# A change to a kernel

A Trainium2 kernel in raw Bass. Each change is traced through the code before it is run; then its result is given, and at the end why.

## The inputs

From the reference program:

~~~python
kernel_name = 'mk_perceiver_d4_seqx_r8_8bc615'
~~~

The reference program's inputs, by name, type and shape:

~~~text
x: float32 [64, 32, 128]
ctx_1024: float32 [64, 257, 128]
mask_BxSxS2_bk1: bool [64, 32, 257]
mask_Bx1xSxS2_bf1: bool [64, 1, 32, 257]
L0_xattn_W_Q: float32 [1024, 128]
L0_xattn_b_Q: float32 [1024]
L0_xattn_W_K: float32 [1024, 128]
L0_xattn_b_K: float32 [1024]
L0_xattn_W_V: float32 [1024, 128]
L0_xattn_b_V: float32 [1024]
L0_xattn_W_out: float32 [128, 1024]
L0_xattn_b_out: float32 [128]
L0_attn_Wq: float32 [128, 1024]
L0_attn_bq: float32 [1024]
L0_attn_Wk: float32 [128, 1024]
L0_attn_bk: float32 [1024]
L0_attn_Wv: float32 [128, 1024]
L0_attn_bv: float32 [1024]
L0_attn_Wo: float32 [1024, 128]
L0_attn_bo: float32 [128]
L0_attn_W1: float32 [128, 512]
L0_attn_b1: float32 [512]
L0_attn_W2: float32 [512, 128]
L0_attn_b2: float32 [128]
L0_attn_g1: float32 [128]
L0_attn_be1: float32 [128]
L0_attn_g2: float32 [128]
L0_attn_be2: float32 [128]
L0_ffn_k0: bool [256, 512]
L0_ffn_k1: bool [512, 512]
L0_ffn_k2: bool [512, 128]
L0_ffn_s0: float32 []
L0_ffn_s1: float32 []
L0_ffn_s2: float32 []
L1_xattn_Wq: float32 [128, 128]
L1_xattn_bq: float32 [128]
L1_xattn_Wk: float32 [128, 128]
L1_xattn_bk: float32 [128]
L1_xattn_Wv: float32 [128, 128]
L1_xattn_bv: float32 [128]
L1_xattn_Wo: float32 [128, 128]
L1_xattn_bo: float32 [128]
L1_attn_norm_w: float32 [128]
L1_attn_norm_b: float32 [128]
L1_attn_qkv_w: float32 [384, 128]
L1_attn_qkv_b: float32 [384]
L1_attn_proj_w: float32 [128, 128]
L1_attn_proj_b: float32 [128]
L1_ffn_Wg: float32 [8, 128, 128]
L1_ffn_Wu: float32 [8, 128, 128]
L1_ffn_Wd: float32 [8, 128, 128]
L1_ffn_Wr: float32 [128, 8]
L1_ffn_temperature: float32 [1]
L2_xattn_Wq: float32 [32, 128]
L2_xattn_bq: float32 [32]
L2_xattn_Wk: float32 [32, 128]
L2_xattn_bk: float32 [32]
L2_xattn_Wv: float32 [128, 128]
L2_xattn_bv: float32 [128]
L2_attn_Wq: float32 [128, 128]
L2_attn_bq: float32 [128]
L2_attn_Wkv_down: float32 [128, 32]
L2_attn_bkv_down: float32 [32]
L2_attn_Wkv_up: float32 [32, 256]
L2_attn_bkv_up: float32 [256]
L2_attn_Wo: float32 [128, 128]
L2_attn_bo: float32 [128]
L2_ffn_Wc: float32 [128, 32, 4]
L2_ffn_bc: float32 [32, 4]
L2_ffn_W1: float32 [32, 4, 128, 32]
L2_ffn_b1: float32 [32, 4, 32]
L2_ffn_W2: float32 [32, 4, 128, 32]
L2_ffn_b2: float32 [32, 4, 128]
L3_xattn_Wq: float32 [128, 128]
L3_xattn_Wk: float32 [128, 8]
L3_xattn_Wv: float32 [128, 8]
L3_xattn_Wp: float32 [128, 128]
L3_xattn_bp: float32 [128]
L3_attn_in_proj_w: float32 [384, 128]
L3_attn_in_proj_b: float32 [384]
L3_attn_out_proj_w: float32 [128, 128]
L3_attn_out_proj_b: float32 [128]
L3_attn_Qp_w: float32 [64, 128]
L3_attn_Qp_b: float32 [64]
L3_attn_Kp_w: float32 [64, 128]
L3_attn_Kp_b: float32 [64]
L3_attn_Vp_w: float32 [128, 128]
L3_attn_Vp_b: float32 [128]
L3_attn_lam: float32 []
L3_attn_ff1_w: float32 [512, 128]
L3_attn_ff1_b: float32 [512]
L3_attn_ff2_w: float32 [128, 512]
L3_attn_ff2_b: float32 [128]
L3_attn_ln1_g: float32 [128]
L3_attn_ln1_b: float32 [128]
L3_attn_ln2_g: float32 [128]
L3_attn_ln2_b: float32 [128]
L3_ffn_gru_w_ih: float32 [3072, 128]
L3_ffn_gru_w_hh: float32 [3072, 1024]
L3_ffn_expr_w: float32 [1024, 128]
L3_ffn_ctx_w: float32 [1024, 128]
L3_ffn_ctx_b: float32 [1024]
L3_ffn_gate_w: float32 [8, 256, 128]
L3_ffn_up_w: float32 [8, 256, 128]
L3_ffn_down_w: float32 [8, 128, 256]
L3_ffn_shared_gate_w: float32 [256, 128]
L3_ffn_shared_up_w: float32 [256, 128]
L3_ffn_shared_down_w: float32 [128, 256]
~~~

## The kernel

This version passes the check below. Parts that the changes do not touch are left out, as marked.

~~~python
from contextlib import ExitStack
import numpy as np
import concourse.bass as bass
from concourse import mybir
F32 = mybir.dt.float32
BF16 = mybir.dt.bfloat16
U8 = mybir.dt.uint8
ALU = mybir.AluOpType
ACT = mybir.ActivationFunctionType
AX = mybir.AxisListType
P = 128
BATCH = 64
# ... lines 13 to 16 left out
BPT = P // SEQ
# ... lines 18 to 38 left out
    def __init__(self, prog, name, total, unit=1):
        self.prog, self.name, self.key, self.total, self.unit = prog, name, SHARED.get(name, name), total, unit
        self.sem, self.base = prog.counter(name, total * unit)
        self.count = 0
    def up(self):
        self.count += 1
        return self.sem
    def wait_ge(self, e, n):
        assert n <= self.total, (self.name, n, self.total)
        if n > 0 and self.prog.seen.get((id(e), self.key), 0) < self.base + n * self.unit:
            self.prog.seen[id(e), self.key] = self.base + n * self.unit
            e.wait_ge(self.sem, self.base + n * self.unit)
class Program:
    def __init__(self, nc, ctx, a):
# ... lines 53 to 55 left out
        self.X = self.fixed("X", [P, NTOK])
# ... lines 57 to 59 left out
        self.ones = self.fixed("ones", [P, P])
# ... lines 61 to 63 left out
        self.banks = ctx.enter_context(nc.psum_tensor("banks", [P, 8 * 512], F32))
        self.bank = [self.banks[:, 512 * n:512 * n + 512] for n in range(8)]
# ... lines 66 to 103 left out
    def fixed(self, name, shape, dt=F32):
# ... lines 105 to 113 left out
class Stage:
    TURN_BANKS = (0, 1, 2, 3)
    def __init__(self, prog, prefix):
        self.prog, self.nc, self.bank, self.index = prog, prog.nc, prog.bank, len(prog.stages)
# ... lines 118 to 123 left out
    def sb(self, name, shape, dt=F32):
        n = size_of(shape, dt)
        at = self.prog.low + self.used if self.left else self.prog.high - self.used - n
        self.used += n
        assert self.used <= self.prog.high - self.prog.low, (name, self.used)
        return self.prog.place(name, shape, dt, at)
    def sig(self, name, total, unit=1):
        return self.prog.tally(name, total, unit)
    def weight(self, name, shape, view, src, dt=F32):
# ... lines 133 to 145 left out
    def rows(self, name, src, dt=F32):
# ... lines 147 to 248 left out
class SoftmaxCrossAttention(Stage):
    UNITS, AHEAD, RING, G = 2 * BPT, 3, 4, 2 * P
    S_BANK, T_BANK, AV, X_BANK = 1, 5, 7, 0
    def __init__(self, prog, prefix, names, scale, mask, masked_to):
# ... lines 253 to 258 left out
        sb, sig = self.sb, self.sig
# ... lines 260 to 272 left out
        RING = self.RING
# ... lines 274 to 291 left out
        self.products_made, self.folded_bias, self.bias_ready = sig("bias_products", 1), sig("folded_bias", 2), sig("bias_ready", 2)
# ... lines 293 to 298 left out
        self.scored, self.nbias_ready, self.exped = sig("scored", 2 * UN), sig("nbias_ready", UN), sig("exped", 2 * UN)
# ... lines 300 to 311 left out
        p, bank = self.prog, self.bank
# ... lines 313 to 375 left out
    def fold(self, e, first, left, right, done, quarters):
        for q in quarters:
            for r in range(4):
                s = slice((4 * q + r) * P, (4 * q + r + 1) * P)
                for half in range(2):
                    rows = slice(64 * half, 64 * half + 64)
# ... lines 382 to 407 left out
    def turn_probs(self, e, g):
        z, v, G = g % 2, g % self.RING, self.G
# ... lines 410 to 416 left out
    def attend(self, e, g):
        b, z, G, av = (g % 8) // 2, g % 2, self.G, self.bank[self.AV]
# ... lines 419 to 436 left out
        bank = self.bank
# ... lines 438 to 491 left out
        bank = self.bank
# ... lines 493 to 650 left out
class HeadCrossAttention(Stage):
    X_BANK, T_BANK, AV, RING, PROBS, V_RING = 4, 5, 7, 4, 5, 6
    BIG = 2.0 ** 100
    def __init__(self, prog, prefix, mats, biases, scale, mask=None, masked_to=None):
        super().__init__(prog, prefix)
        a, w, sb, sig = prog.a, self.w, self.sb, self.sig
# ... lines 657 to 687 left out
        G = BATCH
# ... lines 689 to 697 left out
        self.scored, self.maxed, self.nbias_ready, self.exped = sig("scored", 4 * G), sig("maxed", G), sig("nbias_ready", G), sig("exped", G)
# ... lines 699 to 706 left out
        p, bank = self.prog, self.bank
# ... lines 708 to 775 left out
    def scores(self, e, g):
# ... lines 777 to 782 left out
        for r in range(4):
            rows = slice(32 * r, 32 * r + 32)
# ... lines 785 to 787 left out
        if masked:
            self.mask_mapped.wait_ge(e, t + 1)
            for n in range(2):
                for r in range(4):
                    rows = slice(32 * r, 32 * r + 32)
# ... lines 793 to 813 left out
    def turn_last(self, e, t):
        self.last_taken.wait_ge(e, BPT * (t + 1))
        self.take_x(e, self.diag_ready, t + 1)
        for c in range(4):
            rows = slice(32 * c, 32 * c + 32)
            i = e.matmul(self.bank[self.X_BANK][rows, 0:SEQ], self.p_last[t % 2][rows, :], self.prog.ident[rows, rows], start=True, stop=True,
                         tile_position=(32 * c, 32 * c))
# ... lines 821 to 834 left out
        bank = self.bank
# ... lines 836 to 872 left out
    def copy_keys_values(self, e, g):
# ... lines 874 to 882 left out
        e.copy(self.v[g % self.V_RING][:, :], x[:, 2 * P:4 * P]).then_inc(self.v_ready.up(), 1)
# ... lines 884 to 891 left out
    def copy_pT1(self, e, g):
        self.probs_turned.wait_ge(e, 2 * g + 2)
        self.attended.wait_ge(e, g - 1)
        e.copy(self.pT[1][g % 2][:, :], self.bank[self.T_BANK + 1][:, :]).then_inc(self.pT1_ready.up(), 1)
    def dve(self, e):
        p, bank = self.prog, self.bank
# ... lines 898 to 902 left out
        e.tensor_tensor(self.wo_heads[:, :].rearrange("p (h d) -> p h d", h=H), self.wo[:, :].unsqueeze(1).to_broadcast([P, H, P]),
                        self.head_mask[:, :].unsqueeze(2).to_broadcast([P, H, P]), ALU.mult).then_inc(self.wo_ready.up(), 1)
        p.constants_made.wait_ge(e, 1)
        e.tensor_reduce(self.of_batch[:, :], p.ident[:, :].rearrange("p (c z b r) -> p z b c r", c=4, z=2, b=BPT)[:, 0], AX.XY, ALU.add)
        for g in range(4):
# ... lines 908 to 911 left out
            if g == 1:
                self.take_last_values(e, 3)
                self.prep_pool.wait_ge(e, 1)
                e.tensor_tensor(self.wo4[:, :].rearrange("p (c d) -> p c d", c=4), self.wo[:, :].unsqueeze(1).to_broadcast([P, 4, P]),
                                self.of_group[:, :].unsqueeze(2).to_broadcast([P, 4, P]), ALU.mult).then_inc(self.wo_ready.up(), 1)
# ... lines 917 to 983 left out
    def spread_last(self, e, t):
        self.last_turned.wait_ge(e, t + 1)
        self.output_done.wait_ge(e, t)
        e.tensor_tensor(self.p_diag[:, :].rearrange("p (b q) -> p b q", b=BPT), self.bank[self.X_BANK][:, 0:SEQ].unsqueeze(1).to_broadcast([P, BPT, SEQ]),
                        self.of_batch[:, :].unsqueeze(2).to_broadcast([P, BPT, SEQ]), ALU.mult).then_inc(self.diag_ready.up(), 1)
# ... lines 989 to 1046 left out
    def spread_queries(self, e, t):
# ... lines 1048 to 1052 left out
        e.tensor_tensor(out, q, self.of_group[:, :].unsqueeze(1).unsqueeze(3).to_broadcast(wide), ALU.mult).then_inc(self.q_ready.up(), 1)
# ... lines 1054 to 1125 left out
class L0Attention(Stage):
# ... lines 1127 to 1131 left out
        w, sb, sig = self.w, self.sb, self.sig
        self.Wq, self.Wk, self.Wv, self.Wo = (self.rows(n, w[n]) for n in ("Wq", "Wk", "Wv", "Wo"))
        self.W1, self.W2 = self.rows("W1", w["W1"]), self.rows("W2", w["W2"])
# ... lines 1135 to 1217 left out
    def weights(self, e, r, u):
# ... lines 1219 to 1223 left out
        for q in range(4):
            for b in range(BPT):
                at = slice((4 * j + q) * R4 + s * P + b * SEQ, (4 * j + q) * R4 + s * P + (b + 1) * SEQ)
# ... lines 1227 to 1231 left out
    def apply(self, e, r, u):
# ... lines 1233 to 1236 left out
        for odd in range(2):
            self.o_ready.wait_ge(e, 16 * r + 2 * u - 2 + odd + 1)
            for q in range(4):
                h = 8 * j + 2 * q + odd
                for b in range(BPT):
                    own = slice(b * SEQ, (b + 1) * SEQ)
# ... lines 1243 to 1333 left out
    def take_turned(self, e, r, s, n):
        self.o_turned.wait_ge(e, 8 * r + 2 * s + n + 1)
        self.onto_mm.wait_ge(e, 4 * r + s - 1)
        e.copy(self.oT[s % 2][:, n * 512:(n + 1) * 512], self.turns_bank(s, n)[:, :]).then_inc(self.oT_ready.up(), 1)
# ... lines 1338 to 1350 left out
        bank = self.feature_bank(r, c, 1)
# ... lines 1352 to 1434 left out
    def within_batch(self, e, r, u):
        self.weight_mm.wait_ge(e, 8 * r + u + 1)
        self.apply_mm.wait_ge(e, 16 * r + 2 * (u - 1))
        e.tensor_copy(self.att[u % 2][:, :].rearrange("p (o q) -> p o q", o=2),
                      self.prog.banks[:, 4 * 512:6 * 512].rearrange("p (o q) -> p o q", o=2)[:, :, 0:P]).then_inc(self.att_ready.up(), 1)
    def over_sums(self, e, r, u):
        s, j, z = u // 2, u % 2, (u // 2) % 2
        views = [self.bank[6 + odd][:, 0:4 * 65].rearrange("p (h j) -> p h j", h=4) for odd in range(2)]
        at = lambda odd: slice(4 * (2 * j + odd), 4 * (2 * j + odd) + 4)
# ... lines 1444 to 1451 left out
        for odd in range(2):
            e.tensor_tensor(self.o_tok[z][:, :].rearrange("p (j r o d) -> p j o r d", j=2, r=4, o=2)[:, j, odd], views[odd][:, :, 0:self.DH],
                            rec[:, at(odd)].unsqueeze(2).to_broadcast([P, 4, self.DH]), ALU.mult).then_inc(self.o_ready.up(), 1)
    def add_y(self, e, r, s):
        at = slice(s * P, (s + 1) * P)
        self.y_bo_ready.wait_ge(e, r + 1)
        self.onto_mm.wait_ge(e, 4 * r + s + 1)
        e.tensor_tensor(self.s1[:, at], self.bank[self.TURNS][:, 0:P], self.y_bo[r % 2][:, at], ALU.add).then_inc(self.bo_added.up(), 1)
# ... lines 1460 to 1462 left out
    def pool(self, e):
# ... lines 1464 to 1467 left out
        for r in range(self.ROUNDS):
            at = slice(r * R4, (r + 1) * R4)
# ... lines 1470 to 1561 left out
class L1Attention(Stage):
# ... lines 1563 to 1565 left out
        w, sb, sig, N = self.w, self.sb, self.sig, self.GROUPS
# ... lines 1567 to 1571 left out
        self.same = sb("same_batch", [P, P])
# ... lines 1573 to 1582 left out
        p, bank, N = self.prog, self.bank, self.GROUPS
# ... lines 1584 to 1627 left out
    def act(self, e):
# ... lines 1629 to 1631 left out
        for step in range(N + 4):
            g = step - 3
            if 0 <= g < N:
                self.attended.wait_ge(e, g + 1)
                self.output_done.wait_ge(e, g - 1)
                e.copy(self.oT[g % 2][:, :], self.bank[5][:, :]).then_inc(self.oT_ready.up(), 1)
# ... lines 1638 to 1647 left out
            if g < N:
                self.h_turned.wait_ge(e, g + 1)
                self.v_mm.wait_ge(e, g - 1)
                e.copy(self.hT[g % 2][:, :], self.bank[0][:, :]).then_inc(self.hT_ready.up(), 1)
                if g + 1 < N:
                    self.norm.act(e)
    def dve(self, e):
# ... lines 1655 to 1660 left out
        for step in range(N + 4):
# ... lines 1662 to 1677 left out
            if 0 <= g < N:
                self.scored.wait_ge(e, g + 1)
                self.attended.wait_ge(e, g - 1)
                e.tensor_tensor(four(self.att[g % 2]), four(self.bank[4]), row4(self.same), ALU.mult).then_inc(self.att_ready.up(), 1)
# ... lines 1682 to 1695 left out
    E, I = 8, 128
# ... lines 1697 to 1699 left out
        w, sb, sig, E = self.w, self.sb, self.sig, self.E
# ... lines 1701 to 1716 left out
        bank, E, yT = self.bank, self.E, self.prog.yT
# ... lines 1718 to 1766 left out
        E = self.E
# ... lines 1768 to 1841 left out
        r, x, X = n // self.E, n % self.E, self.prog.X
# ... lines 1843 to 1853 left out
class L2CrossAttention(Stage):
    DQ, RING = 32, 6
    def __init__(self, prog, prefix):
        super().__init__(prog, prefix)
        w, sb, sig, DQ = self.w, self.sb, self.sig, self.DQ
# ... lines 1859 to 1883 left out
        p, bank = self.prog, self.bank
# ... lines 1885 to 1954 left out
    def act(self, e):
# ... lines 1956 to 1961 left out
        for step in range(NT + 5):
            for phase in (4, 3, 1, 0):
# ... lines 1964 to 1977 left out
                if phase == 3:
                    self.attended.wait_ge(e, t + 1)
                    self.U_turned.wait_ge(e, t - 1)
                    e.copy(self.U[z][:, :], self.bank[5][:, 0:P]).then_inc(self.U_ready.up(), 1)
                if phase == 4:
                    self.U_turned.wait_ge(e, t + 1)
                    self.output_done.wait_ge(e, t - 1)
                    e.copy(self.UT[z][:, :], self.bank[6][:, 0:P]).then_inc(self.UT_ready.up(), 1)
# ... lines 1986 to 1989 left out
    def dve(self, e):
        bank, scale = self.bank, self.DQ ** -0.5
        self.weights_wait(e)
        e.tensor_copy(self.bq_all[:, :], self.bq[:, 0:1].to_broadcast([self.DQ, P])).then_inc(self.copied.up(), 1)
# ... lines 1994 to 2061 left out
class TurnedHeads:
    def __init__(self, stage, jobs, turn_banks, out_banks, scale, buffers, rows):
        sb, sig = stage.sb, stage.sig
        self.bank, self.turn_banks, self.out_banks, self.scale, self.ident = stage.bank, turn_banks, out_banks, scale, stage.prog.ident
        self.own_weights = sb("own_weights", [rows, 512])
        self.own, self.ones = sb("own_head", [P, 4]), sb("head_ones", [P, 32])
# ... lines 2068 to 2074 left out
    def make_own(self, e):
        own = self.own
# ... lines 2077 to 2084 left out
    def make_weights(self, e, weights):
        own = self.own_weights
# ... lines 2087 to 2104 left out
        bank, s = self.bank[self.turn_banks[j % len(self.turn_banks)]], self.s[j % len(self.s)]
# ... lines 2106 to 2110 left out
    def turn_act(self, e, j):
        self.turned.wait_ge(e, j + 1)
        self.applied.wait_ge(e, j - 1)
        e.copy(self.pT[j % 2][:, :], self.bank[self.turn_banks[j % len(self.turn_banks)]][:, :]).then_inc(self.pT_ready.up(), 1)
    def apply_pe(self, e, j, values):
        bank, pT = self.bank[self.out_banks[j % len(self.out_banks)]], self.pT[j % 2]
# ... lines 2117 to 2127 left out
        bank, sm = self.bank[self.out_banks[j % len(self.out_banks)]], self.sum[j % 2]
# ... lines 2129 to 2132 left out
class LatentHeads(TurnedHeads):
    def __init__(self, stage, jobs, score_banks, turn_banks, out_banks, scale, table, rows):
        super().__init__(stage, jobs, turn_banks, out_banks, scale, 2, rows)
        sb, sig = stage.sb, stage.sig
# ... lines 2137 to 2152 left out
    def mask_pool(self, e, j, kT):
        k4, kb = self.kh[j % 2][:, :].rearrange("p (b h q) -> p b h q", b=BPT, h=H), kT.rearrange("p (b q) -> p b q", b=BPT)
        self.scored.wait_ge(e, j - 1)
        e.tensor_tensor(k4[:, 2:4], kb[:, 2:4].unsqueeze(2).to_broadcast([P, 2, H, SEQ]),
                        self.head_mask[:, :].unsqueeze(1).unsqueeze(3).to_broadcast([P, 2, H, SEQ]), ALU.mult).then_inc(self.kh_pool.up(), 1)
# ... lines 2158 to 2165 left out
        bank, kh = self.bank[self.score_banks[j % 2]], self.kh[j % 2]
# ... lines 2167 to 2175 left out
        z, bank = j % 2, self.bank[self.score_banks[j % 2]]
# ... lines 2177 to 2188 left out
class L2Attention(Stage):
    DL, RING, PHASES, TURN = 32, 8, 12, 7.5
    def __init__(self, prog, prefix):
        super().__init__(prog, prefix)
        w, sb, sig, DL, RING = self.w, self.sb, self.sig, self.DL, self.RING
# ... lines 2194 to 2228 left out
    def pe(self, e):
        p, bank, attn = self.prog, self.bank, self.attn
# ... lines 2231 to 2234 left out
        e.matmul(bank[7][:, 0:P], self.bv_col[:, 0:1].to_broadcast([P, P]), self.Wo[:, :], start=True, stop=True).then_inc(self.b_v_out.up(), 1)
# ... lines 2236 to 2275 left out
    def act(self, e):
# ... lines 2277 to 2280 left out
        for t, phase, r in self.each((self.TURN, 3, 4, 6, 7)):
# ... lines 2282 to 2286 left out
            if phase == 3:
                self.own_mm.wait_ge(e, t + 1)
                attn.applied.wait_ge(e, t - self.RING + 1)
                e.copy(self.own_v[r][:, :], self.bank[2][:, :]).then_inc(self.own_ready.up(), 1)
# ... lines 2291 to 2298 left out
        p, bank, attn = self.prog, self.bank, self.attn
# ... lines 2300 to 2372 left out
        attn, X = self.attn, self.prog.X
# ... lines 2374 to 2391 left out
class RowTiledHeads(TurnedHeads):
    def __init__(self, stage, jobs, turn_banks, out_banks, scale):
        super().__init__(stage, jobs, turn_banks, out_banks, scale, 4, P)
        sb, sig = stage.sb, stage.sig
        self.banks = stage.prog.banks
# ... lines 2397 to 2420 left out
    def scores_pe(self, e, r, qT):
        self.kh_made.wait_ge(e, r + 1)
        self.pT_ready.wait_ge(e, 4 * r)
        for x in range(4 * BPT):
            s, b = x // BPT, x % BPT
            for g in range(4):
                rows = slice(32 * g, 32 * g + 32)
# ... lines 2428 to 2430 left out
    def softmax_dve(self, e, j):
# ... lines 2432 to 2438 left out
        e.tensor_tensor(self.s[n][:, :].rearrange("p (g m k) -> p g m k", g=4, k=SEQ), of_tile,
                        by_group(self.mx[n]).unsqueeze(3).to_broadcast([P, 4, 4, SEQ]), ALU.subtract).then_inc(self.s_ready.up(), 1)
class L3Attention(Stage):
# ... lines 2442 to 2446 left out
        w, sb, sig, R, N = self.w, self.sb, self.sig, self.R, self.ROUNDS
# ... lines 2448 to 2478 left out
    def pe(self, e):
# ... lines 2480 to 2483 left out
        e.matmul(self.bank[7][:, 0:P], self.b_v[:, 0:1].to_broadcast([P, P]), self.outT[:, :], start=True, stop=True).then_inc(self.b_v_out.up(), 1)
# ... lines 2485 to 2490 left out
        for r in range(N + 1):
# ... lines 2492 to 2500 left out
            if r < N:
                own = lambda s: self.own_v[:, s * 512:(s + 1) * 512]
# ... lines 2503 to 2518 left out
    def project(self, e, r, first):
        R = self.R
        for n, left in enumerate((self.inT[:, 0:P], self.inT[:, P:2 * P], self.QKT[:, 0:R], self.QKT[:, R:2 * R])):
            if first <= n < first + 2:
                if n > 1:
                    self.proj_ready.wait_ge(e, 4 * r + n - 1)
                e.matmul(self.bank[2 + n % 2][0:left.shape[1], :], left, self.prog.yT[:, r * R4:(r + 1) * R4], start=True, stop=True).then_inc(self.proj_mm.up(), 1)
# ... lines 2526 to 2566 left out
    def sparse_output(self, e, r):
        self.spT_ready.wait_ge(e, r + 1)
        self.V_ready.wait_ge(e, r + 1)
        for s in range(4):
            at = slice(s * P, (s + 1) * P)
            i = e.matmul(self.bank[self.SPARSE][:, at], self.spT[:, at], self.V2[:, at], start=True, stop=True)
        i.then_inc(self.sparse_out.up(), 1)
    def dense_output(self, e, r):
        self.s2_ready.wait_ge(e, r)
        for s in range(4):
            at = slice(s * P, (s + 1) * P)
# ... lines 2578 to 2581 left out
        bank, attn, N = self.bank, self.attn, self.ROUNDS
# ... lines 2583 to 2627 left out
    def take_values(self, e, r, s):
        self.attn.applied.wait_ge(e, 4 * r)
        self.own_mm.wait_ge(e, 4 * r + s + 1)
        e.copy(self.own_v[:, s * 512:(s + 1) * 512], self.bank[self.OWN_BANKS[s % 2]][:, :]).then_inc(self.own_ready.up(), 1)
# ... lines 2632 to 2636 left out
    def take_projections(self, e, r, first):
        self.attn.scored.wait_ge(e, r)
        self.sparse_mm.wait_ge(e, r)
        for n, (t, b) in enumerate(((self.qT, self.b_qk[:, 0:1]), (self.kT, self.b_qk[:, 1:2]), (self.QT, self.b_Q[:, 0:1]), (self.KT, self.b_K[:, 0:1]))):
            if first <= n < first + 2:
                self.proj_mm.wait_ge(e, 4 * r + n + 1)
                e.activation(t[:, :], self.bank[2 + n % 2][0:t.shape[0], :], ACT.Identity, bias=b).then_inc(self.proj_ready.up(), 1)
    def dve(self, e):
        p, bank, attn, N = self.prog, self.bank, self.attn, self.ROUNDS
# ... lines 2646 to 2726 left out
    def sparse_max(self, e, r):
# ... lines 2728 to 2732 left out
        e.tensor_tensor(A3, S3, self.amx[:, :].unsqueeze(2).to_broadcast([P, 4, SEQ]), ALU.subtract).then_inc(self.sparse_sub.up(), 1)
# ... lines 2734 to 2783 left out
class L2Ffn(Stage):
    E, SETS, F, PAIRS = 32, 4, 32, 16
    ES = E * SETS
    def __init__(self, prog, prefix):
        super().__init__(prog, prefix)
        w, sb, sig, E, ES, PAIRS = self.w, self.sb, self.sig, self.E, self.ES, self.PAIRS
        whole = lambda t: t[:, :]
        self.Wc = self.rows("Wc", w["Wc"].rearrange("d e s -> d (e s)"))
# ... lines 2792 to 2796 left out
        self.W2 = self.weight("W2", [P, E * P], whole, w["W2_T"])
        self.end_of_weights()
        self.pick, self.G = sb("pick", [P, NTOK]), sb("G", [P, ES * BATCH])
# ... lines 2800 to 2802 left out
        self.rb = [sb("rb", [P, 512]) for _ in range(4)]
        self.norm_signals()
        self.logit_mm, self.logit_ready, self.pick_ready, self.pick_turned, self.pick_tok_ready, self.gather_mm, self.G_dve, self.G_act = (
            sig(n, 4) for n in ("logit_mm", "logit_ready", "pick_ready", "pick_turned", "pick_tok_ready", "gather_mm", "gathered_dve", "gathered_act"))
        self.inner_mm, self.inner_ready, self.expert_mm, self.G_back = (
            sig(n, PAIRS) for n in ("inner_mm", "inner_ready", "expert_mm", "G_back"))
        self.R_turned, self.rb_ready, self.spread_mm, self.x_done = (sig(n, NT) for n in ("R_turned", "rb_ready", "spread_mm", "x_done"))
        self.G3 = self.G[:, :].rearrange("p (x b) -> p x b", b=BATCH)
# ... lines 2811 to 2816 left out
    def pe(self, e):
        p, bank = self.prog, self.bank
        self.norm_pe(e, (0, 1, 2))
        self.weights_wait(e)
        for g, phase in self.staggered(4, (2, 1, 0), 2):
# ... lines 2822 to 2834 left out
            if phase == 2:
                self.pick_tok_ready.wait_ge(e, g + 1)
                self.n_yT.wait_ge(e, 4)
                self.G_dve.wait_ge(e, g)
                self.G_act.wait_ge(e, g)
                for s in range(4):
                    for b in range(BPT):
                        lo, at = b * SEQ, slice(s * P, (s + 1) * P)
# ... lines 2843 to 2848 stand in the diff
            if phase == 0:
                self.inner_pe(e, n)
            if phase == 2:
                self.expert_pe(e, n)
        self.G_back.wait_ge(e, self.PAIRS)
        for t, phase in self.staggered(NT, (2, 0), 2):
            z, r = t % 2, t % 4
            if phase == 0:
                self.rb_ready.wait_ge(e, t - 1)
                for b in range(BPT):
                    i = e.transpose(bank[z][:, b * P:(b + 1) * P], self.G3[:, :, 4 * t + b], p.ident[:, :])
                i.then_inc(self.R_turned.up(), 1)
            if phase == 2:
                self.rb_ready.wait_ge(e, t + 1)
                self.x_done.wait_ge(e, t - 1)
                for b in range(BPT):
# ... lines 2865 to 2870 stand in the diff
            x = 2 * n + k
            for s in range(self.SETS):
                i = e.matmul(self.bank[n % 2][32 * s:32 * s + 32, k * BATCH:(k + 1) * BATCH], self.W1[:, x * P + 32 * s:x * P + 32 * s + 32],
                             self.G[:, x * 256 + s * BATCH:x * 256 + (s + 1) * BATCH], start=True, stop=True, tile_position=(0, 32 * s))
# ... lines 2875 to 2886 stand in the diff
        bank = self.bank
        self.norm_act_yT(e, (0, 1))
        self.norm_act_std(e)
        self.norm_act_yT(e, (2, 3))
        self.weights_wait(e)
        for g, phase in self.staggered(4, (2, 1), 2):
            if phase == 1:
                self.pick_turned.wait_ge(e, g + 1)
                self.gather_mm.wait_ge(e, g - 1)
                e.copy(self.pick_tok[g % 2][:, :], bank[1][:, :]).then_inc(self.pick_tok_ready.up(), 1)
# ... lines 2897 to 2904 stand in the diff
            self.expert_mm.wait_ge(e, n - 3)
            for k in range(2):
                at = slice(k * BATCH, (k + 1) * BATCH)
                i = e.activation(self.inner[n % 4][:, at], bank[n % 2][:, at], ACT.Relu, bias=self.b1[:, 2 * n + k:2 * n + k + 1])
            i.then_inc(self.inner_ready.up(), 1)
        for t in range(NT):
            self.R_turned.wait_ge(e, t + 1)
            self.spread_mm.wait_ge(e, t - 3)
            e.copy(self.rb[t % 4][:, :], bank[t % 2][:, :]).then_inc(self.rb_ready.up(), 1)
# ... lines 2914 to 2918 left out
    def dve(self, e):
        bank, X = self.bank, self.prog.X
# ... lines 2921 to 2923 left out
        for g, phase in self.staggered(4, (2, 0), 2):
            if phase == 0:
                lg, mx = self.lg[g % 2], self.mx[g % 2]
                self.logit_mm.wait_ge(e, g + 1)
                e.scalar_tensor_tensor(b32(lg[:, :]), b32(bank[0][:, :]), self.bc[:, 0:1], self.tie[:, :].unsqueeze(1).to_broadcast([P, 16, SEQ]),
                                       ALU.add, ALU.add).then_inc(self.logit_ready.up(), 1)
                e.drain()
                e.tensor_reduce(mx[:, :], b32(lg[:, :]), AX.X, ALU.max)
                e.drain()
                e.tensor_tensor(b32(self.pick[:, g * R4:(g + 1) * R4]), b32(lg[:, :]), mx[:, :].unsqueeze(2).to_broadcast([P, 16, SEQ]),
# ... lines 2934 to 2946 stand in the diff
            x = X[:, t * P:(t + 1) * P]
            self.spread_mm.wait_ge(e, t + 1)
            e.tensor_tensor(x, x, bank[2 + t % 2][:, 0:P], ALU.add).then_inc(self.x_done.up(), 1)
            if t % 4 == 3 and t < 12:
# ... lines 2951 to 2954 left out
class L3Ffn(Stage):
    E, F, HID, HALF, Q, GROUP = 8, 256, 8 * P, 512, 256, 8
    BANK_R, BANK_HN, BANK_XN, BANK_ZA, BANK_ZB, BANK_TA, BANK_TB, BANK_GR = range(8)
    TILES = [(r, 8) for r in range(4)] + [(r, x) for r in range(4) for x in range(8)]
    def __init__(self, prog, prefix, out):
        super().__init__(prog, prefix)
        w, sb, sig, E, HID, HALF, F = self.w, self.sb, self.sig, self.E, self.HID, self.HALF, self.F
# ... lines 2962 to 2965 left out
        self.b0 = sb("b0", [P, HALF])
        for hf in range(2):
            self.more(self.b0[hf * BATCH:(hf + 1) * BATCH, :], w["ctx_b"][hf * HALF:(hf + 1) * HALF].partition_broadcast(BATCH))
# ... lines 2969 to 2976 left out
        self.late = [(Wz[:, :], w["w_hh_T"][1])]
        self.exprT = sb("exprT", [P, HID])
        self.late.append((self.exprT[:, :], w["expr_T"]))
        self.gate, self.up, self.down = (sb(n, [P, NX * F]) for n in ("gateT", "upT", "downT"))
# ... lines 2981 to 2990 stand in the diff
        whole = self.used
        self.used = start
        self.h = [[sb("h", [P, R4]) for _ in range(2)] for _ in range(2)]
        self.nm = {n: sb(n, [P, NE]) for n in ("num", "den", "tmp", "cos", "key", "pick", "one", "order", "expr2", "state2")}
# ... lines 2995 to 3001 left out
        S = SEQ
# ... lines 3003 to 3005 left out
        self.rb_ready, self.ex_mm, self.gr_mm, self.pr_ready, self.sq_ready, self.expr_summed, self.dv_ready = (
            sig(n, k * S) for n, k in (("rb_ready", 1), ("ex_mm", 1), ("gr_mm", 1), ("pr_ready", 1), ("sq_ready", 2), ("expr_summed", 2), ("dv_ready", 1)))
        G = SEQ // self.GROUP
        self.z_loaded, self.expr_loaded, self.moe_loaded = sig("z_loaded", 1, 16), sig("expr_loaded", 1, 16), sig("moe_loaded", 3, 16)
        self.gram_sum, self.gram_root, self.own_ready, self.own_mm = sig("gram_sum", 2 * G), sig("gram_root", 2 * G), sig("own_ready", G), sig("own_mm", G)
# ... lines 3011 to 3021 left out
    def norm_act_yT(self, e):
        p = self.prog
        by_time = p.yT[:, :].rearrange("p (t b) -> p b t", b=BATCH)
        for q in range(4):
            self.n_turned.wait_ge(e, q + 1)
            e.copy(by_time[:, 16 * q:16 * q + 16], p.bank[q][:, :].rearrange("p (b t) -> p b t", t=SEQ)).then_inc(self.n_yT.up(), 1)
# ... lines 3028 to 3045 left out
        p, bank, E = self.prog, self.bank, self.E
# ... lines 3047 to 3050 left out
        for hf in range(2):
# ... lines 3052 to 3066 left out
    def product(self, e, b, gate, kc, cols, start, stop, i):
        n = cols.stop - cols.start
        for hf in range(2):
# ... lines 3070 to 3072 left out
            else:
                at = ((kc % 4) * 2 + kc // 4) * BATCH
                lhs, rhs = self.hT[:, at:at + BATCH], self.W[gate][:, kc, hf * self.HALF + cols.start:hf * self.HALF + cols.stop]
            mm = e.matmul(self.bank[b][hf * BATCH:(hf + 1) * BATCH, 0:n], lhs, rhs, start=start, stop=stop, tile_position=(0, hf * BATCH))
# ... lines 3077 to 3086 left out
    def step_pe(self, e, i):
        every, cA, cB = slice(0, self.HALF), slice(0, self.Q), slice(self.Q, self.HALF)
# ... lines 3089 to 3115 left out
    def gram_pe(self, e, i):
        if i % self.GROUP == 2 and i > self.GROUP or i == SEQ:
            self.own_ready.wait_ge(e, self.own_mm.count + 1)
            e.matmul(self.bank[self.BANK_TB][:, self.Q:], self.same[:, :], self.own[:, :], start=True, stop=True).then_inc(self.own_mm.up(), 1)
    def routing_pe(self, e, slot):
        TA, GR, HALF = self.bank[self.BANK_TA], self.bank[self.BANK_GR], self.HALF
        self.hT_ready.wait_ge(e, 2 * slot + 4)
        self.sq_ready.wait_ge(e, 2 * slot)
        self.expr_loaded.wait_ge(e, 1)
        for hf in range(2):
            i = e.matmul(TA[hf * BATCH:(hf + 1) * BATCH, :], self.prog.yT[:, slot * BATCH:(slot + 1) * BATCH],
                         self.exprT[:, hf * HALF:(hf + 1) * HALF], start=True, stop=True, tile_position=(0, hf * BATCH))
        i.then_inc(self.ex_mm.up(), 1)
# ... lines 3129 to 3135 stand in the diff
        self.norm_act_std(e)
        self.norm_act_yT(e)
        for i in range(SEQ):
            for half, (b, turned) in enumerate(((self.BANK_TA, self.ha_turned), (self.BANK_TB, self.hb_turned))):
# ... lines 3140 to 3142 left out
                e.copy(self.hT[:, half * Q:(half + 1) * Q], bank[b][:, 0:Q]).then_inc(self.hT_ready.up(), 1)
# ... lines 3144 to 3157 left out
        e.copy(self.hT[:, :], bank[self.BANK_TB][:, :]).then_inc(self.hT_ready.up(), 1)
# ... lines 3159 to 3189 left out
    def routing_act(self, e, slot):
        self.pr_ready.wait_ge(e, slot + 1)
        self.expr_summed.wait_ge(e, 2 * slot)
        e.activation(self.sq[:, :], self.bank[self.BANK_TA][:, :], ACT.Square).then_inc(self.sq_ready.up(), 1)
        self.expr_summed.wait_ge(e, 2 * slot + 1)
        e.activation(self.sq[:, :], self.hb[:, :], ACT.Square).then_inc(self.sq_ready.up(), 1)
    def dve(self, e):
        p, bank, E, HALF, Q = self.prog, self.bank, self.E, self.HALF, self.Q
        self.norm_dve(e)
        self.n_yT.wait_ge(e, 4)
        e.tensor_reduce(self.mean[:, :], p.yT[:, :].rearrange("p (t b) -> p b t", b=BATCH), AX.X, ALU.add)
        e.drain()
# ... lines 3202 to 3207 stand in the diff
            e.tensor_tensor(self.hb[:, s], bank[5][:, s], self.b0[:, s], ALU.add).then_inc(self.h_ready.up(), 1)
        e.drain()
        d_, n_, t_, r_, z_, hb = self.d_, self.n_, self.t_, self.r_, self.z_, self.hb
        for i in range(SEQ):
# ... lines 3212 to 3237 left out
    def gram_lengths(self, e, g):
        wide = lambda t: t[:, :].rearrange("p (m f) -> p m f", f=self.E)
        M = 4 * self.GROUP
        G = wide(self.gram)[:, g * M:(g + 1) * M]
        e.tensor_tensor(wide(self.own), G, self.expert(M), ALU.mult)
        e.drain()
        e.tensor_reduce(self.inv[:, :], wide(self.own), AX.X, ALU.add).then_inc(self.gram_sum.up(), 1)
    def expert(self, m):
        return self.same_expert[:, :].unsqueeze(1).to_broadcast([P, m, self.E])
# ... lines 3247 to 3251 left out
    def gram_scaled(self, e, g):
        wide = lambda t: t[:, :].rearrange("p (m f) -> p m f", f=self.E)
        M = 4 * self.GROUP
        by_row = self.inv[:, :].unsqueeze(2).to_broadcast([P, M, self.E])
        self.gram_root.wait_ge(e, 2 * g + 1)
        self.inverse(e)
        e.tensor_tensor(wide(self.own), by_row, self.expert(M), ALU.mult).then_inc(self.own_ready.up(), 1)
        e.tensor_tensor(wide(self.dev), wide(self.gram)[:, g * M:(g + 1) * M], by_row, ALU.mult)
        e.drain()
    def gram_deviation(self, e, g):
# ... lines 3262 to 3269 left out
        e.tensor_reduce(self.dev2[:, :], wide(self.dev), AX.X, ALU.add).then_inc(self.gram_sum.up(), 1)
    def gram_penalty(self, e, g):
# ... lines 3272 to 3277 left out
        e.tensor_reduce(self.pen[:, g:g + 1], self.pb[:, :], AX.X, ALU.add)
# ... lines 3279 to 3283 left out
            self.gram_scaled(e, g)
        if g >= 0 and phase == 3:
            self.gram_penalty(e, g)
    def gram_dve_spread(self, e, i):
# ... lines 3288 to 3305 stand in the diff
    def pool(self, e):
        E = self.E
        s3 = self.same[:, :].rearrange("p (b e) -> p b e", e=E)
        e.memset(self.same[:, :], 1.0)
# ... lines 3310 to 3315 left out
        for slot in range(SEQ):
            self.hT_ready.wait_ge(e, 2 * slot + 4)
            self.gr_mm.wait_ge(e, slot)
            e.tensor_copy(self.rb[:, :].rearrange("p (b q) -> p q b", q=E), self.hT[:, :].rearrange("p (q b) -> p q b", q=E)).then_inc(self.rb_ready.up(), 1)
# ... lines 3320 to 3324 left out
        self.expr_summed.wait_ge(e, 2 * SEQ)
        for name, src in (("num", self.s_num), ("expr2", self.s_expr), ("state2", self.s_state)):
            for t in range(2):
                for hf in range(2):
                    e.tensor_copy(A[name][t * BATCH:(t + 1) * BATCH, :, hf * 4:hf * 4 + 4],
                                  src[hf * BATCH:(hf + 1) * BATCH, :].rearrange("p (j t c) -> p t j c", t=2, c=4)[:, t])
                    e.drain()
            e.drain().then_inc(self.scores_in.up(), 1)
    def tail_dve(self, e):
        E, bank = self.E, self.bank
        A = {n: t[:, :] for n, t in {**self.nm, **self.sm}.items()}
        te = lambda n: A[n].rearrange("p (t e) -> p t e", e=E)
        col = lambda n: A[n].unsqueeze(2).to_broadcast([P, NT, E])
# ... lines 3338 to 3350 left out
        def RD(o, a, op):
            e.tensor_reduce(A[o], te(a), AX.X, op)
# ... lines 3353 to 3375 left out
        e.tensor_reduce(self.pen1[:, :], self.pen[:, :], AX.X, ALU.add).then_inc(self.pen_ready.up(), 1)
# ... lines 3377 to 3416 left out
        (r, x), down, share, X = self.TILES[n], self.bank[4 + n % 2], self.nm["pick"], self.prog.X
# ... lines 3418 to 3427 left out
    def moe_pe(self, e):
        self.moe_loaded.wait_ge(e, 3)
        for n in range(len(self.TILES)):
# ... lines 3431 to 3433 left out
            if n == 2:
                self.pen_ready.wait_ge(e, 1)
                e.matmul(self.bank[self.BANK_GR][:, 0:1], self.prog.ones[:, :], self.pen1[:, :], start=True, stop=True).then_inc(self.pen_mm.up(), 1)
# ... lines 3437 to 3472 left out
def laid_out(inputs):
# ... lines 3474 to 3498 left out
    G = f["gru_w_hh"].shape[1]
# ... lines 3500 to 3541 left out
        prog = Program(nc, ctx, a)
        make_stages(prog, out)
        stages, closed = prog.stages, prog.closed
        for s, after in zip(stages, stages[1:]):
# ... lines 3546 to 3604 left out
~~~

## The check

Each version is built for the chip and then run in the instruction-level simulator with its race detector on. The run must end, and the outputs must be finite and agree with the reference within bounds. A version can fail by a data race, a semaphore race, a deadlock, NaN or inf, wrong values, a read of memory that it has not written, or a refusal by the build. The simulator fills memory that was never written with NaN and refuses most reads of bytes that still belong to an earlier tile.

## Change 1, to the kernel above

~~~diff
--- before.py
+++ after.py
@@ -2843,6 +2843,7 @@
                         i = e.matmul(bank[2 + b][:, at], p.y[lo:lo + SEQ, g * R4 + s * P:g * R4 + (s + 1) * P],
                                      self.pick_tok[g % 2][lo:lo + SEQ, at], start=True, stop=True)
                 i.then_inc(self.gather_mm.up(), 1)
+        self.keep_warm(e, bank[6], 3)
         self.G_dve.wait_ge(e, 4)
         self.G_act.wait_ge(e, 4)
         for n, phase in self.staggered(self.PAIRS, (2, 0), 2):
@@ -2865,6 +2866,11 @@
                     i = e.matmul(bank[2 + z][b * SEQ:(b + 1) * SEQ, 0:P], self.pick[:, t * P + b * SEQ:t * P + (b + 1) * SEQ],
                                  self.rb[r][:, b * P:(b + 1) * P], start=True, stop=True, tile_position=(0, b * SEQ))
                 i.then_inc(self.spread_mm.up(), 1)
+    def gathered(self, g, b):
+        return self.G3[:, :, 16 * g:16 * g + 16].rearrange("p x (s b) -> p x s b", b=BPT)[:, :, :, b]
+    def keep_warm(self, e, bank, times):
+        for _ in range(times):
+            e.matmul(bank[:, :], self.prog.ones[:, :], self.prog.y[:, 0:512], start=True, stop=True)
     def inner_pe(self, e, n):
         self.inner_ready.wait_ge(e, n - 1)
         for k in range(2):
@@ -2875,12 +2881,12 @@
         i.then_inc(self.inner_mm.up(), 1)
     def expert_pe(self, e, n):
         self.inner_ready.wait_ge(e, n + 1)
-        self.G_back.wait_ge(e, n)
+        self.G_back.wait_ge(e, n - 1)
         for k in range(2):
-            x = 2 * n + k
+            x, at = 2 * n + k, n % 2 * 2 * BATCH + k * BATCH
             for s in range(self.SETS):
                 rows = slice(32 * s, 32 * s + 32)
-                i = e.matmul(self.bank[4 + s][:, k * BATCH:(k + 1) * BATCH], self.W2[rows, x * P:(x + 1) * P],
+                i = e.matmul(self.bank[4 + s][:, at:at + BATCH], self.W2[rows, x * P:(x + 1) * P],
                              self.inner[n % 4][rows, k * BATCH:(k + 1) * BATCH], start=True, stop=True)
         i.then_inc(self.expert_mm.up(), 1)
     def act(self, e):
@@ -2897,8 +2903,7 @@
             if phase == 2:
                 self.gather_mm.wait_ge(e, g + 1)
                 for b in (1, 2, 3):
-                    for s in range(4):
-                        i = e.copy(self.G3[:, :, 16 * g + 4 * s + b], bank[2 + b][:, s * P:(s + 1) * P])
+                    i = e.copy(self.gathered(g, b), bank[2 + b][:, :].rearrange("p (s x) -> p x s", s=4))
                 i.then_inc(self.G_act.up(), 1)
         for n in range(self.PAIRS):
             self.inner_mm.wait_ge(e, n + 1)
@@ -2934,13 +2939,12 @@
                                 ALU.is_equal).then_inc(self.pick_ready.up(), 1)
             if phase == 2:
                 self.gather_mm.wait_ge(e, g + 1)
-                for s in range(4):
-                    i = e.tensor_copy(self.G3[:, :, 16 * g + 4 * s], bank[2][:, s * P:(s + 1) * P])
-                i.then_inc(self.G_dve.up(), 1)
-        of_sets = self.prog.banks[:, 4 * 512:8 * 512].rearrange("p (s c) -> p s c", s=4)[:, :, 0:2 * BATCH].rearrange("p s (k b) -> p k s b", k=2)
+                e.tensor_copy(self.gathered(g, 0), bank[2][:, :].rearrange("p (s x) -> p x s", s=4)).then_inc(self.G_dve.up(), 1)
+        of_sets = [self.prog.banks[:, 4 * 512:8 * 512].rearrange("p (s c) -> p s c", s=4)[:, :, z * P:(z + 1) * P].rearrange("p s (k b) -> p k s b", k=2)
+                   for z in range(2)]
         for n in range(self.PAIRS):
             self.expert_mm.wait_ge(e, n + 1)
-            e.tensor_tensor(self.G[:, n * 512:(n + 1) * 512].rearrange("p (k s b) -> p k s b", k=2, s=4), of_sets,
+            e.tensor_tensor(self.G[:, n * 512:(n + 1) * 512].rearrange("p (k s b) -> p k s b", k=2, s=4), of_sets[n % 2],
                             self.b2[:, 8 * n:8 * n + 8].rearrange("p (k s) -> p k s", k=2).unsqueeze(3).to_broadcast([P, 2, 4, BATCH]),
                             ALU.add).then_inc(self.G_back.up(), 1)
         for t in range(NT):
@@ -2981,10 +2985,10 @@
         self.late_moe = [(self.gate[:, :], w["gate_T"]), (self.up[:, :], w["up_T"]), (self.down[:, :], w["down_T"])]
         self.s_num, self.s_expr, self.s_state = (sb(n, [P, NG]) for n in ("s_num", "s_expr", "s_state"))
         self.gram = sb("gram", [P, NG * E])
-        self.same, self.same_expert = sb("same_token", [P, P]), sb("same_expert", [P, E])
+        self.same, self.same_expert, self.same_half = sb("same_token", [P, P]), sb("same_expert", [P, E]), sb("same_half", [P, BATCH])
         self.hb, self.hT, self.mean = sb("hb", [P, HALF]), sb("hT", [P, HID * BATCH // P]), sb("mean", [P, BATCH])
         self.r_, self.z_, self.n_, self.d_, self.t_ = (sb(n, [P, HALF]) for n in ("r", "z", "n", "d", "t"))
-        self.rb, self.dv, self.pr, self.sq = (sb(n, [P, HALF]) for n in ("rb", "dv", "pr", "sq"))
+        self.rb, self.dv, self.pr, self.sq = (sb(n, [P, c]) for n, c in (("rb", HALF), ("dv", HALF // 2), ("pr", HALF), ("sq", HALF)))
         self.own, self.dev = sb("own", [P, 4 * self.GROUP * E]), sb("dev", [P, 4 * self.GROUP * E])
         self.inv, self.dev2, self.pb = (sb(n, [P, 4 * self.GROUP]) for n in ("inv", "dev2", "pb"))
         self.pen, self.pen1 = sb("pen", [P, SEQ // self.GROUP]), sb("pen1", [P, 1])
@@ -3129,7 +3133,9 @@
         self.rb_ready.wait_ge(e, slot + 1)
         self.dv_ready.wait_ge(e, slot)
         for g in range(4):
-            i = e.matmul(GR[:, g * P:(g + 1) * P], self.rb[:, g * P:(g + 1) * P], self.rb[:, g * P:(g + 1) * P], start=True, stop=True)
+            for hf in range(2):
+                own = self.rb[:, g * P + hf * BATCH:g * P + (hf + 1) * BATCH]
+                i = e.matmul(GR[hf * BATCH:(hf + 1) * BATCH, g * BATCH:(g + 1) * BATCH], own, own, start=True, stop=True, tile_position=(0, hf * BATCH))
         i.then_inc(self.gr_mm.up(), 1)
     def act(self, e):
         p, bank, E, Q = self.prog, self.bank, self.E, self.Q
@@ -3202,6 +3208,7 @@
         e.tensor_scalar(self.mean[:, :], self.mean[:, :], 1.0 / SEQ, None, ALU.mult).then_inc(self.mean_ready.up(), 1)
         self.same_made.wait_ge(e, 1)
         e.tensor_reduce(self.same_expert[:, :], p.ident[:, :].rearrange("p (b e) -> p e b", e=E), AX.X, ALU.add)
+        e.tensor_tensor(self.same_half[:, :], self.same[:, 0:BATCH], self.same[:, BATCH:P], ALU.add)
         self.h0_mm.wait_ge(e, 1)
         for half in range(2):
             s = slice(half * Q, (half + 1) * Q)
@@ -3288,18 +3295,18 @@
         if i > self.GROUP and i % self.GROUP == 2:
             self.gram_deviation(e, i // self.GROUP - 1)
     def routing_dve(self, e, slot):
-        groups = lambda t: t[:, :].rearrange("p (c d) -> p c d", c=4)
+        groups = lambda t: t.rearrange("p (c d) -> p c d", c=4)
         at, E, GR = slice(4 * slot, 4 * slot + 4), self.E, self.bank[self.BANK_GR]
         self.ex_mm.wait_ge(e, slot + 1)
         e.tensor_tensor(self.pr[:, :], self.hb[:, :], self.bank[self.BANK_TA][:, :], ALU.mult).then_inc(self.pr_ready.up(), 1)
         self.pr_ready.wait_ge(e, slot + 1)
-        e.tensor_reduce(self.s_num[:, at], groups(self.pr), AX.X, ALU.add)
+        e.tensor_reduce(self.s_num[:, at], groups(self.pr[:, :]), AX.X, ALU.add)
         self.sq_ready.wait_ge(e, 2 * slot + 1)
-        e.tensor_reduce(self.s_expr[:, at], groups(self.sq), AX.X, ALU.add).then_inc(self.expr_summed.up(), 1)
+        e.tensor_reduce(self.s_expr[:, at], groups(self.sq[:, :]), AX.X, ALU.add).then_inc(self.expr_summed.up(), 1)
         self.gr_mm.wait_ge(e, slot + 1)
-        e.tensor_tensor(groups(self.dv), groups(GR), self.same[:, :].unsqueeze(1).to_broadcast([P, 4, P]), ALU.mult).then_inc(self.dv_ready.up(), 1)
+        e.tensor_tensor(groups(self.dv[:, :]), groups(GR[:, 0:4 * BATCH]), self.same_half[:, :].unsqueeze(1).to_broadcast([P, 4, BATCH]), ALU.mult).then_inc(self.dv_ready.up(), 1)
         self.sq_ready.wait_ge(e, 2 * slot + 2)
-        e.tensor_reduce(self.s_state[:, at], groups(self.sq), AX.X, ALU.add).then_inc(self.expr_summed.up(), 1)
+        e.tensor_reduce(self.s_state[:, at], groups(self.sq[:, :]), AX.X, ALU.add).then_inc(self.expr_summed.up(), 1)
         self.dv_ready.wait_ge(e, slot + 1)
         e.tensor_reduce(self.gram[:, 4 * E * slot:4 * E * (slot + 1)].rearrange("p (g f) -> p g f", g=4),
                         self.dv[:, :].rearrange("p (g b f) -> p g f b", g=4, f=E), AX.X, ALU.add)
~~~

### Trace

1. Hunks in order.
 - `L2Ffn.pe`: `keep_warm` puts three matmuls into bank 6, reading `ones` and `y[:, 0:512]`.
 - New helpers `gathered` and `keep_warm`.
 - `expert_pe`: the wait drops from `G_back` n to n - 1, and the columns become `n % 2 * 128 + k * 64` in banks 4 to 7.
 - ACT gather: four copies per b become one, banks 3 to 5 into `G`.
 - DVE gather: four copies become one, bank 2 into `G`. `of_sets` becomes two column views.
 - `L3Ffn` tiles: `same_half` [128, 64] is added, and `dv` shrinks from 512 to 256 columns.
 - `routing_pe`: four 128-column Gram products become eight 64-column ones in `GR`.
 - `dve`: writes `same_half`. `routing_dve`: `groups` takes an AP, and the mask product covers 256 columns.

2. `keep_warm`. Does anyone still hold bank 6? The gather uses banks 2 + b for b = 0..3, which is 2 to 5; logits use bank 0 and turned picks bank 1. Any normalisation read of a bank is finished at `n_yT` 4, for which the PE already waits in the gather. The later writers of bank 6 are expert matmuls on the same engine. The Trainium skill's TensorE page says MATMULs start and complete in program order, so `expert_mm` also covers the three. The output is 512 fp32 columns, one bank. `y` is written because the gather read all its rows, and `ones` is a fixed constant whose writer lies in left-out lines. Nothing fails here in the printed lines.

3. Gather views. `G3[:, :, 16g:16g+16]` split as (s b) with b fixed gives [128, x = 128, s = 4], naming element 16g + 4s + b. The source `"p (s x) -> p x s"` names bank column 128s + x. For g = 0, b = 1, s = 3, x = 5: destination (5, 13), source 389; the old loop had `16 * g + 4 * s + b` = 13 and column 3*128 + 5. For g = 3, b = 3, s = 3 the index is 63, inside 64. ACT signals on its last copy, b = 3, and that is still in its FIFO after b = 1 and 2. The mapping matches.

4. Expert columns. With n = 0, k = 0 and 1 use columns 0:64 and 64:128; n = 1 uses 128:192 and 192:256; n = 15 uses the same as n = 1. `of_sets[0]` reads 0:128 and `of_sets[1]` reads 128:256 of banks 4 to 7. Values line up. Can expert n overwrite what DVE has not read? The same columns were last read at n - 2, and `G_back.wait_ge(e, n - 1)` means DVE has finished trips 0..n-2. The byte-level WAR closes.

5. Does the bank stay exclusive? The PSUM page of the Trainium skill says TensorE writes and VectorE accesses on one bank × quadrant collide even at disjoint columns, and that the guard must be by bank. Trip n = 1: `self.G_back.wait_ge(e, 0)` emits nothing. `expert_pe(1)` also waits `inner_ready` 2, which comes from ACT after `inner_mm` 2. The printed stagger puts `expert_pe(0)` two slots behind `inner_pe(0)`, so `inner_pe(1)` is normally already issued by then. DVE trip 0 starts at `expert_mm` 1 and reads banks 4, 5, 6 and 7 at columns 0:128 on all partitions. Expert 1 writes banks 4 to 7 at columns 128:256 on all 128 output partitions.

6. Does any other chain order that pair? Expert n waits `inner_ready` n + 1. ACT trip n waits `inner_mm` n + 1 and `expert_mm` n - 3; neither depends on DVE trip n - 1. The PE work between expert 0 and expert 1 is `inner_pe(2)`, which waits `inner_ready` 1 only. Middle trip n = 8: the wait is `G_back` 7, meaning DVE finished trip 6, while trip 7 may be reading banks 4 to 7 as expert 8 writes them. Last trip n = 15: the wait is 14, and trip 14 may be in flight. Before the change, `G_back` n ended DVE's trip n - 1 first. So the removed unit of wait was the only bank guard.

7. Is overlap plausible in time? DVE's instruction has 2*4*64 = 512 elements from PSUM, about (120 + 512)/0.96 = 658 ns by the VectorE page's table. `inner_pe` is eight 64-column matmuls, of comparable scale, and expert n then lasts eight more. Nothing guarantees separation. The passing code treats such a case as needing order: `routing_act` waits `pr_ready` before its Square of `BANK_TA`, although DVE's multiply only reads that bank.

8. Gram products. `own` is 64 columns of `rb` at g*128 + hf*64, holding eight tokens of eight experts. Output partition hf*64 + m is column g*128 + hf*64 + m, the same row meaning as before. For hf = 1 the output starts at partition 64 with `tile_position=(0, 64)`, as in the printed `ex_mm` matmul. Columns g*64:(g+1)*64 end at 256. The other half of each old product was masked to zero anyway.

9. Mask. `same` has ones for the same token, so rows 0:64 have ones only in columns 0:64 and rows 64:128 only in 64:128. The sum of both halves gives the required block diagonal. `same_made` is awaited before it, and a DVE drain follows before the first `routing_dve`. `dv` reduces as (g b f) = 4*8*8 = 256, giving [128, 4, 8]. Other users of `dv`, if any, are left out.

10. Space: `same_half` adds 256 B per partition and `dv` frees 1024 B, a net fall of 768 B. No refusal follows.

11. Weighing. Views, Gram and mask close, and semaphore totals are unchanged. The one open place is step 5: TensorE writing one half of banks 4 to 7 while VectorE reads the other half, with no ordering. It depends on whether the detector judges by bank or only by bytes, and possibly on timing; the list of failures names bank conflicts. The forecast is a race in `L2Ffn`, first possible at expert 1 against DVE trip 0.

Verdict before the run: it fails with a data race (chance of passing: 36 in 100).

### Result

The version failed with a data race.

~~~text
PsumBankConflict: PSUM bank conflict (core 0): DVE READ(banks) and the earlier PE WRITE(banks) both use PSUM bank 4, partitions 0-31, and nothing orders them: the earlier instruction is PE instruction #8727 and engine DVE is only synchronized with PE instructions through #8714.
Prior Instruction I-11885 :  PE Matmult out=[dt.float32@banks_set+2240:[[4096, 128], [1, 64]]] in=[dt.float32@inner_441_489_set+64:[[128, 32], [1, 64]], dt.float32@W2_431_479_set+384:[[4096, 32], [1, 128]]] start_tensor_calc=True stop_tensor_calc=True tile_size=(32, 128) tile_position=(0, 0) 
Current Instruction I-31465 : DVE TensorTensor wait:S[folded_bias]>=3 out=[dt.float32@G_433_481_set:[[8192, 128], [1, 512]]] in=[dt.float32@banks_set+2048:[[4096, 128], [64, 2], [512, 4], [1, 64]], dt.float32@b2_429_477_set:[[128, 128], [1, 8], [0, 64]]] op=AluOpType.add  update:S[nbias_ready]++1
~~~

## Trying a fix

Step 5 found it. Offset 2240 is bank 4, column 192, and `W2` offset 384 is x = 3, so PE #8727 belongs to expert 1. DVE's read at 2048 into `G` offset 0 is trip 0, synchronized through #8714 only. Expert n needs `G_back` n, because all four banks are shared.

~~~diff
--- before.py
+++ after.py
@@ -2882,5 +2882,5 @@
     def expert_pe(self, e, n):
         self.inner_ready.wait_ge(e, n + 1)
-        self.G_back.wait_ge(e, n - 1)
+        self.G_back.wait_ge(e, n)
         for k in range(2):
             x, at = 2 * n + k, n % 2 * 2 * BATCH + k * BATCH
~~~

Expert n now starts after DVE trip n - 1 has read banks 4 to 7, and DVE trip n still waits for `expert_mm` n + 1, so both directions are ordered by bank. Trip n - 1 needs only `expert_mm` n, so no cycle arises, and no total or space changes. The alternating columns stay and match `of_sets`. The remaining risk is a fault in `L3Ffn` that this stop hid, perhaps a left-out user of `dv` or `GR`. Chance of passing: 88 in 100.

The patched version passed the check.

The run confirms that `G_back` n orders expert n after DVE trip n - 1, and the check found no fault behind the first; the patched version was not run on a chip. The patch cures the fault and gives up the overlap of expert n with DVE trip n - 1. The alternating columns stay, but two column ranges of one bank never admitted that overlap safely. No run tested the gather, `keep_warm` or Gram hunks alone.

## Why change 1 failed

The deciding rule is exclusivity by bank × quadrant, from the Trainium skill's PSUM page: a TensorE write and a VectorE read of one bank in one 32-partition quadrant need an order even at disjoint columns. Before the change, `self.G_back.wait_ge(e, n)` supplied it.

A chip could be harmed: that page measures PSUM_COLLISION and wrong read data for such a pair when the accesses overlap in time. The simulator's report shows missing order, not such an overlap.

The trace in hindsight. The trace's forecast was right, and by the right cause. Steps 5 and 6 decided it and hold. One statement in step 11 is false: the printed list of failures does not name bank conflicts; it names a data race, and the run reports the bank conflict under that heading. The failing run settles step 11's doubt: the report names a bank and partitions 0-31 for accesses at disjoint columns, so the detector does not go by bytes alone, and missing order is enough. Steps 2, 5 and 9 leaned on left-out lines for the writer of `ones`, the stagger and other users of `dv`. The patched version keeps the gather views, `keep_warm`, the Gram change and the column split, and it passes with them together.

To carry over. When a change double-buffers PSUM by columns inside one bank and loosens the reader-to-writer wait, check order by bank and 32-partition quadrant between engines, since disjoint columns do not separate the accesses of two engines.
